# A change to a kernel

A Trainium2 kernel in raw Bass. Each change is traced through the code before it is run; then its result is given, and at the end why.

## The inputs

From the reference program:

~~~python
kernel_name = 'mk_conv_preact_d2_conv_nchw512_6231d8'
~~~

The reference program's inputs, by name, type and shape:

~~~text
x: float32 [16, 512, 32, 32]
L0_conv_q_w: float32 [512, 512]
L0_conv_kv_w: float32 [1024, 512]
L0_conv_dw_w: float32 [512, 1, 3, 3]
L0_conv_dw_b: float32 [512]
L0_conv_bn_gamma: float32 [512]
L0_conv_bn_beta: float32 [512]
L0_conv_bn_mean: float32 [512]
L0_conv_bn_var: float32 [512]
L0_conv_pw_w: float32 [512, 512, 1, 1]
L0_conv_pw_b: float32 [512]
L0_conv_proj_w: float32 [512, 512]
L0_conv_proj_b: float32 [512]
L0_conv_enh1_w: float32 [512, 512]
L0_conv_enh1_b: float32 [512]
L0_conv_enh2_w: float32 [512, 512]
L0_conv_enh2_b: float32 [512]
L1_conv_bias: float32 [512]
L1_conv_up_filter: float32 [12]
L1_conv_down_filter: float32 [12]
~~~

## The kernel

This version passes the check below. Parts that the changes do not touch are left out, as marked.

~~~python
from contextlib import ExitStack
import concourse.bass as bass
from concourse import mybir
F32 = mybir.dt.float32
F32R = mybir.dt.float32r
I32 = mybir.dt.int32
U32 = mybir.dt.uint32
ALU = mybir.AluOpType
ACT = mybir.ActivationFunctionType
AX = mybir.AxisListType
P = 128
B, C, H, W = 16, 512, 32, 32
N = H * W
CT = C // P
NT = N // P
HALF = 512
HEADS, POOL = 8, 7
AG = POOL * POOL
PAIR = 2 * AG
AGS = HEADS * AG
HD = C // HEADS
SCALE = float(HD) ** -0.5
GROUP = C // 32
# ... lines 24 to 30 left out
WH, WW = MR + 5, MC + 5
WIN_N = WH * WW
# ... lines 33 to 37 left out
ITEMS = len(PATCHES) // 2
STEPS = 2 * ITEMS
RING = 4
CHAIN_BEFORE, CHAIN_IMAGE = 36, 77
PCHAIN_BEFORE, PCHAIN_IMAGE = 24, 27
STAT1_AT, NORM1_AT, PAD1_AT = 1, 2, 8
# ... lines 44 to 49 stand in the diff
SECTION_ROWS = [(max(0, PATCHES[ps[0]][0] - 5), min(H, PATCHES[ps[-1]][0] - 5 + WH)) for ps in SECTION_PATCHES]
Z_AT = {ITEMS * pair + SECTION_PATCHES[z][-1] // 2 + 2: (pair, z) for pair in range(2) for z in range(3)}
Z_LAST = (1, 2)
def z_bank(pair, z, c):
    return 2 * ((3 * pair + z) % 2) + c
# ... lines 55 to 60 left out
def build(nc, x, wq, wk, wvT, pwT, projT, proj, w1T, w2T, dw_w, dw_b, bn_g, bn_b, bn_m, bn_v, pw_b,
          proj_b, enh1_b, enh2_b, bias, up_f, down_f, out, agent_dram, filt_dram):
    with ExitStack() as ctx:
# ... lines 64 to 69 left out
        def sem(name):
            return ctx.enter_context(nc.semaphore(name))
        w_q, w_k, w_vT, w_projT, w_p1 = [sb(n, [P, CT, C]) for n in ("w_q", "w_k", "w_vT", "w_projT", "w_p1")]
        w_2T_hl = sb("w_2T_hl", [P, 2, CT, C], F32R)
        ident = sb("ident", [P, P])
# ... lines 75 to 83 left out
        xin = sb("xin", [P, CT, N])
        xn, xn_r = overlay("xn", [P, CT, N])
        x2, x2_r = overlay("x2", [P, CT, N])
        reg_m, reg_m_r = overlay("reg_m", [P, HEADS // 2, C])
        m_hi = reg_m_r[0:PAIR]
        prep = reg_m[:].rearrange("p t c -> p (t c)")
        at_bd = prep[:, 0:AGS].rearrange("p (t a) -> p t a", a=PAIR)
        pooled, conv, ctmp = [prep[:, AGS + k * CT * AG:AGS + (k + 1) * CT * AG]
                              .rearrange("p (t i j) -> p t i j", i=POOL, j=POOL) for k in range(3)]
        MIX = AGS + 4 * CT * AG
        mix_out = prep[0:AG, MIX:MIX + C]
        mix_in = prep[:, MIX + C:MIX + C + CT * AG].rearrange("p (t i j) -> p t i j", i=POOL, j=POOL)
        pwo = prep[:, AGS + 3 * CT * AG:AGS + 4 * CT * AG].rearrange("p (t a) -> p t a", a=AG)
        xwin, reg_f = overlay("xwin", [P, RING, C])
        f_hi = reg_f[0:PAIR]
        reg_a, reg_a_r = overlay("reg_a", [P, NT * C + NT * AGS + 3 * CT * AGS])
        def part(start, *shape, of=reg_a):
            n = 1
            for k in shape:
                n *= k
            names = "abcd"[:len(shape)]
# ... lines 105 to 111 stand in the diff
        xpad = part(0, CT, len(COLS), BAND_N).rearrange("p t n (h w) -> p t n h w", w=WW)
        LOW = 2 * len(COLS) * BAND_N
        f_lo = part(LOW, CT, C, of=reg_a_r)[0:PAIR]
        m_lo = part(LOW + CT * C, CT, C, of=reg_a_r)[0:PAIR]
        m_tmp = part(LOW + 2 * CT * C, C)[0:PAIR]
        h1_tmp = part(LOW + 2 * CT * C, 2, HALF)
        pw_in, p1_in, w2_in = [part(k * CT * C, CT, C) for k in range(3)]
        reg_y, reg_y_r = overlay("reg_y", [P, 2 * CT * N])
        h1_hi = reg_y_r[:, 0:CT * N].rearrange("p (t n) -> p t n", t=CT)
        h1_lo = xn_r
# ... lines 122 to 128 stand in the diff
        cpad = reg_y[:, CPAD:CPAD + CT * (POOL + 2) ** 2].rearrange("p (t i j) -> p t i j", t=CT, i=POOL + 2)
        PWT = CPAD + CT * (POOL + 2) ** 2
        w_pwT = reg_y[:, PWT:PWT + CT * C].rearrange("p (t n) -> p t n", t=CT)
        ypt = reg_y[:, 0:RING * HALF].rearrange("p (s c) -> p s c", c=HALF)
        agg = sb("agg", [P, HEADS // 2, PAIR])
        ATI = PWT + CT * C
        at_in = reg_y[0:PAIR, ATI:ATI + CT * P].rearrange("p (t d) -> p t d", t=HEADS // 2)
        kmax = sb("kmax", [PAIR, HEADS // 2])
        ones = sb("ones", [P, 1])
        krec = sb("krec", [PAIR, HEADS // 2])
        qmax, qsum = sb("qmax", [P, 2, HEADS]), sb("qsum", [P, 2, HEADS])
# ... lines 140 to 148 left out
        frow = [x2[0:WIN_N, 2, 2 * MR * j:2 * MR * j + 2 * MR] for j in range(2)]
        fcol = [x2[0:WIN_N, 3, 2 * MC * j:2 * MC * j + 2 * MC] for j in range(2)]
        psum = ctx.enter_context(nc.psum_tensor("psum", [P, 8, HALF], F32))
        par_load, row_load = sem("par_load"), sem("row_load")
        p1_load, kq_load, v_load, proj_load, w2_load = [sem(n) for n in ("p1_load", "kq_load", "v_load", "proj_load", "w2_load")]
        f_store, f_load = sem("f_store"), sem("f_load")
        pool_setup = sem("pool_setup")
        w_split, pw_load = sem("w_split"), sem("pw_load")
        h1_full, h1_low = sem("h1_full"), sem("h1_low")
        f_low, m_high, m_low, qT_low = sem("f_low"), sem("m_high"), sem("m_low"), sem("qT_low")
        v_op, v_tap, v_p1, v_b1, v_dn, v_bias = [sem(n) for n in ("v_op", "v_tap", "v_p1", "v_b1", "v_dn", "v_bias")]
        pe_p1, pe_b1, pe_dn = sem("pe_p1"), sem("pe_b1"), sem("pe_dn")
        chain, pchain = sem("v_chain"), sem("pool_chain")
        x_first = [sem(f"x_first{t}") for t in range(CT)]
        x_loaded, x2_moved = sem("x_loaded"), sem("x2_moved")
        stat_ready, gstat_ready, norm_ready = sem("stat_ready"), sem("gstat_ready"), sem("norm_ready")
        stat1_ready, gstat1_ready, norm1_ready = sem("stat1_ready"), sem("gstat1_ready"), sem("norm1_ready")
        gs_read = [sem("gs0_read"), sem("gs1_read")]
        xn_ready, pool_ready, conv_ready = sem("xn_ready"), sem("pool_ready"), sem("conv_ready")
        pn_ready, mix_made, mix_ready, mix_stored, mix_loaded = (
            sem("pn_ready"), sem("mix_made"), sem("mix_ready"), sem("mix_stored"), sem("mix_loaded"))
# ... lines 170 to 176 stand in the diff
        xT_made = sem("xT_made")
        xT_ready = [sem("xT_ready_act"), sem("xT_ready_dve")]
        krec_ready = sem("krec_ready")
        sq_made, qsub_ready, qexp_ready, qrec_ready, qp_ready = (
            sem("sq_made"), sem("qsub_ready"), sem("qexp_ready"), sem("qrec_ready"), sem("qp_ready"))
        px_made, px_ready, agg_made, agg_ready = sem("px_made"), sem("px_ready"), sem("agg_made"), sem("agg_ready")
        f_made, f_ready, m_made, m_ready = sem("f_made"), sem("f_ready"), sem("m_made"), sem("m_ready")
        qT_made = sem("qT_made")
        qT_ready = [sem("qT_ready_act"), sem("qT_ready_dve")]
        h1_made, h1_ready, o_made, x2_ready = sem("h1_made"), sem("h1_ready"), sem("o_made"), sem("x2_ready")
        border_ready = sem("border_ready")
        xpad_ready = [sem("xpad_ready_act"), sem("xpad_ready_dve")]
        win_made, win_ready = sem("win_made"), sem("win_ready")
        up_made, relu_ready, up_read = sem("up_made"), sem("relu_ready"), sem("up_read")
        y_ready = sem("y_ready")
        z_made, z_ready = sem("z_made"), sem("z_ready")
# ... lines 193 to 200 left out
        def token_tile(nt):
            start = 2 * P * (nt // 2) + nt % 2
            return slice(start, start + 2 * P - 1, 2)
        def carry(eng, mine):
# ... lines 205 to 211 stand in the diff
        def _(sp):
            def load_x(i, first=False):
                for t in range(CT):
                    sp.dma_start(xin[:, t, :], x[i].rearrange("(t p) n -> t p n", p=P)[t])\
                        .then_inc(x_first[t] if first else x_loaded, 16)
            def load_pw():
                sp.dma_start(w_pwT, tiles(pwT)).then_inc(pw_load, 16)
            def mix_bounce(i):
                sp.wait_ge(mix_ready, i + 1)
                sp.dma_start(agent_dram[1].rearrange("(a c) -> a c", a=AG), mix_out).then_inc(mix_stored, 16)
                sp.wait_ge(mix_stored, 16 * i + 16)
                sp.dma_start(mix_in.rearrange("p t i j -> p t (i j)"),
                             agent_dram[1].rearrange("(t p a) -> p t a", t=CT, p=P)).then_inc(mix_loaded, 16)
            def agent_bounce(i, first=False):
                sp.wait_ge(pwo_ready, i + 1)
                sp.dma_start(agent_dram[0].rearrange("(t p a) -> p t a", t=CT, p=P), pwo).then_inc(at_stored, 16)
                sp.wait_ge(at_stored, 16 * i + 16)
                if not first:
                    sp.wait_ge(at_turned, i)
                for hh in range(2):
                    src = agent_dram[0].rearrange("(t h i d) -> h i t d", t=HEADS // 2, h=2, i=AG)[hh]
                    sp.dma_start(at_in[AG * hh:AG * hh + AG, :, HD * hh:HD * hh + HD], src).then_inc(at_loaded, 16)
            def store(b, pair, half):
                sp.wait_ge(z_ready, 12 * b + 6 * pair + (4 if half == 0 else 6))
                for c in range(2):
                    t = 2 * pair + c
                    sp.dma_start(out[b].rearrange("(t p) n -> t p n", p=P)[t, :, HALF * half:HALF * half + HALF],
                                 x2[:, t, HALF * half:HALF * half + HALF]).then_inc(x2_moved, 16)
            load_x(0, first=True)
# ... lines 241 to 251 stand in the diff
                sp.dma_start(filt_dram[j:j + 1, 16:16 + TAPS], row(f)).then_inc(f_store, 16)
            sp.wait_ge(f_store, 48)
            for j in range(2):
                for dst, start, steps in ((frow[j], 10, [[2, WH], [0, WW], [1, 2 * MR]]),
                                          (fcol[j], 2, [[0, WH], [2, WW], [1, 2 * MC]])):
                    sp.dma_start(dst,
                                 bass.AP(tensor=filt_dram.tensor, offset=FILT * j + start, ap=steps)).then_inc(f_load, 16)
# ... lines 259 to 264 stand in the diff
                    load_pw()
                store(b, 0, 0)
# ... lines 267 to 273 left out
            with sp.Fori(0, B - 1, 1) as b:
                image(b, True)
            image(B - 1, False)
            sp.wait_ge(x2_moved, 16 + 16 * 8 * B)
        @block.gpsimd
        def _(pool):
# ... lines 280 to 286 left out
            pool.memset(ident[:], 0.0)
# ... lines 288 to 309 left out
            def agent_conv(i, base):
# ... lines 311 to 329 left out
                for k in range(9):
                    win = cpad[:, :, k // 3:k // 3 + POOL, k % 3:k % 3 + POOL]
                    tap = tapw[:, :, k:k + 1].rearrange("p t (a b) -> p t a b", a=1).broadcast_to([P, CT, POOL, POOL])
# ... lines 333 to 338 left out
                tb = tapb[:].rearrange("p (t o) -> p t o", o=1).broadcast_to([P, CT, AG])
# ... lines 340 to 343 left out
            def image(b, ahead):
                links[0] = 0
                base = PCHAIN_BEFORE + PCHAIN_IMAGE * b
                for n in range(NT):
                    pool.wait_ge(qrec_ready, NT * b + n + 1)
# ... lines 349 to 355 stand in the diff
                            if k < NT - 1:
                                link(ins, base)
# ... lines 358 to 367 left out
                for i in range(8):
# ... lines 369 to 371 left out
                    pool.tensor_tensor(h1_lo[:, f, cs], h1_tmp[:, i % 2, :], h1_hi[:, f, cs].bitcast(F32), ALU.subtract)\
# ... lines 373 to 385 left out
        def _(act):
            def copy(out_, in_, scale=1.0):
                return act.activation(out_, in_, ACT.Copy, scale=scale)
            def norm_x(i, t):
                act.wait_ge(norm_ready, i + 1)
                act.activation(xn[:, t, :], xin[:, t, :], ACT.Identity, scale=rstd[0][:, t:t + 1],
                               bias=shift[0][:, t:t + 1]).then_inc(xn_ready, 1)
            def turn_agents(i):
                act.wait_ge(at_turned, i + 1)
# ... lines 395 to 401 stand in the diff
            for dst, src, loaded in ((pw_in, proj, p1_load), (p1_in, w1T, p1_load), (w_pwT, pwT, pw_load), (w_k[:], wk, kq_load),
                                     (w_q[:], wq, kq_load), (w_vT[:], wvT, v_load), (w_projT[:], projT, proj_load),
                                     (w2_in, w2T, w2_load)):
                act.dma_start(dst, tiles(src)).then_inc(loaded, 16)
# ... lines 406 to 412 stand in the diff
                    act.wait_ge(xT_made, NT * b + n + 1)
# ... lines 414 to 420 stand in the diff
                def q_exp(n):
                    act.wait_ge(qsub_ready, NT * b + n + 1)
# ... lines 423 to 455 stand in the diff
                    copy(f_hi[:, t, :], psum[0:PAIR, 4 + t, :], krec[:, t:t + 1]).then_inc(f_ready, 1)
                for t in range(1, 4):
                    act.wait_ge(m_made, 4 * b + t + 1)
                    copy(m_hi[:, t, :], psum[0:PAIR, t, :], krec[:, t:t + 1]).then_inc(m_high, 1)
                for i in range(8):
                    nh, f = i // 4, i % 4
                    act.wait_ge(h1_made, 8 * b + i + 1)
                    act.activation(h1_hi[:, f, HALF * nh:HALF * nh + HALF], psum[:, (4 + i) % 8, :], ACT.Relu,
                                   bias=b1p[:, f:f + 1]).then_inc(h1_ready, 1)
                def pad(t, n):
                    c0, at, cn = SPANS[n]
                    act.activation(xpad[:, t, n, 5:5 + H, at:at + cn],
                                   x2[:, t, :].rearrange("p (h w) -> p h w", h=H)[:, :, c0:c0 + cn],
                                   ACT.Identity, scale=rstd[1][:, t:t + 1], bias=shift[1][:, t:t + 1])\
# ... lines 470 to 473 left out
                def win_copy(s):
                    act.wait_ge(win_made, STEPS * b + s + 1)
                    copy(xwin[0:WIN_N, s % RING, :], psum[0:WIN_N, 4 + s % 2, :]).then_inc(win_ready, 1)
                def relu(s):
                    act.wait_ge(up_made, STEPS * b + s + 1)
                    act.activation(ypt[:, s % RING, :], psum[:, 6 + s % 2, :], ACT.Relu, scale=1.0 - SLOPE)\
# ... lines 480 to 483 left out
                for s in range(STEPS):
# ... lines 485 to 492 left out
                    if ahead:
                        if XN_AT <= s < XN_AT + CT:
                            norm_x(b + 1, s - XN_AT)
# ... lines 496 to 502 stand in the diff
                image(b, True)
            image(B - 1, False)
        @block.vector
        def _(dve):
# ... lines 507 to 513 left out
            def rsqrt(v, y, base, part=None):
                a, c = nt1[:, 0:v.shape[1]], nt2[:, 0:v.shape[1]]
                if part in (None, 0):
# ... lines 517 to 519 left out
                for step in range(1, 4):
                    if part in (None, step):
# ... lines 522 to 533 left out
            def group_norm(made, i, bank, which, tiles_, base, ready, part=None):
                n = len(tiles_)
                ts = slice(tiles_[0], tiles_[-1] + 1)
                if part in (None, 0):
# ... lines 538 to 542 left out
                    link(dve.scalar_tensor_tensor(nv[:, 0:n], gs[:, ts, 1], GN_EPS, nt1[:, 0:n], ALU.add, ALU.subtract), base)
                if part is None:
                    rsqrt(nv[:, 0:n], rstd[which][:, ts], base)
                elif 1 <= part <= 4:
                    rsqrt(nv[:, 0:n], rstd[which][:, ts], base, part - 1)
                if part in (None, NORM_PARTS - 1):
                    dve.scalar_tensor_tensor(shift[which][:, ts], gs[:, ts, 0], -1.0, rstd[which][:, ts], ALU.mult, ALU.mult)\
                        .then_inc(ready, 1)
            def pool_rows(i_img, i):
                r0, r1 = WIN[i]
                src = xin[:].rearrange("p t (h w) -> p t w h", h=H)[:, :, :, r0:r1]
                return dve.tensor_reduce(rowsum[:, :, i, :], src, AX.X, ALU.add)
            def pool_cols(j):
                c0, c1 = WIN[j]
                return dve.tensor_reduce(pooled.rearrange("p t i j -> p (t i) j")[:, :, j:j + 1],
                                         rowsum.rearrange("p t i w -> p (t i) w")[:, :, c0:c1], AX.X, ALU.add)
# ... lines 559 to 561 left out
            def pwo_copy(i, bank, first=False):
                dve.wait_ge(pw_ready, i + 1)
                if not first:
                    dve.wait_ge(at_loaded, 32 * i)
# ... lines 566 to 574 stand in the diff
                for half in range(2):
                    ins = bn_stats(xin, t, half)
# ... lines 577 to 589 left out
            link(dve.tensor_tensor(nt1, par[:, 0, :], par[:, 3, :], ALU.subtract), 0)
            link(dve.tensor_tensor(nt1, nt1, ny, ALU.mult), 0)
            link(dve.tensor_tensor(tapb[:], nt1, par[:, 2, :], ALU.add), 0)
            dve.tensor_tensor(tapw[:], tapw[:], ny.rearrange("p (t o) -> p t o", o=1).broadcast_to([P, CT, 9]),
# ... lines 594 to 601 left out
            for j, dst, gain in ((0, op_up[0:WIN_N, 0], 4.0), (0, op_up[0:WIN_N, 1], 4.0), (1, x2[0:WIN_N, 1, 0:PT_N], ROOT2)):
                ins = dve.scalar_tensor_tensor(
                    dst.rearrange("p (r s) -> p r s", r=2 * MR),
# ... lines 605 to 611 stand in the diff
            dve.wait_ge(pe_dn, 1)
            dve.tensor_copy(op_dn[:].rearrange("p a b -> p (a b)"), psum[:, 6, 0:WIN_N]).then_inc(v_dn, 1)
# ... lines 614 to 621 stand in the diff
                base = CHAIN_BEFORE + CHAIN_IMAGE * b
                def k_max(n):
                    dve.wait_ge(sT_ready, NT * b + n + 1)
                    ins = dve.tensor_tensor(kmax_run, pT[:, 0, :] if n == 1 else kmax_run, pT[:, n, :], ALU.max)
                    if n < NT - 1:
                        link(ins, base)
                    else:
# ... lines 629 to 646 stand in the diff
                                      ALU.subtract).then_inc(qsub_ready, 1)
                def q_sum(n):
                    dve.wait_ge(qexp_ready, NT * b + n + 1)
                    if n >= 2:
                        dve.wait_ge(qp_ready, NT * b + n - 1)
                    link(dve.tensor_reduce(qsum[:, n % 2, :].rearrange("p (h o) -> p h o", o=1),
                                           qp[:, n % 4, :].rearrange("p (h a) -> p h a", h=HEADS), AX.X, ALU.add), base)
                    dve.reciprocal(qsum[:, n % 2, :], qsum[:, n % 2, :]).then_inc(qrec_ready, 1)
                def qT_rest(n):
                    hi, src = qT_hi[0:PAIR, n], psum[0:PAIR, 6 + n % 2, :].rearrange("p (t n) -> p t n", t=4)
                    if n % 2:
                        dve.wait_ge(qT_made, NT * b + n + 1)
# ... lines 659 to 693 stand in the diff
                for hh in range(2):
# ... lines 695 to 702 stand in the diff
                    return dve.scalar_tensor_tensor(low[:, t, :], src, krec[:, t:t + 1], high[:, t, :].bitcast(F32),
                                                    ALU.mult, ALU.subtract)
                for t in range(4):
                    rest(f_lo, f_hi, psum[0:PAIR, 4 + t, :], t, f_ready, 4 * b + t + 1).then_inc(f_low, 1)
                dve.wait_ge(m_made, 4 * b + 1)
                link(dve.scalar_tensor_tensor(m_tmp, psum[0:PAIR, 0, :], krec[:, 0:1], m_bias[:], ALU.mult, ALU.add), base)
                link(dve.tensor_copy(m_hi[:, 0, :], m_tmp), base)
                link(dve.tensor_tensor(m_lo[:, 0, :], m_tmp, m_hi[:, 0, :].bitcast(F32), ALU.subtract), base, carried=False)
# ... lines 711 to 716 left out
                for t in range(1, 4):
                    rest(m_lo, m_hi, psum[0:PAIR, t, :], t, m_high, 3 * b + t).then_inc(m_low, 1)
# ... lines 719 to 752 left out
                def z_add(pair, z):
                    dve.wait_ge(z_made, 6 * b + 3 * pair + z + 1)
                    if z:
                        dve.wait_ge(z_ready, 12 * b + 6 * pair + 2 * z)
                    r0, r1 = SECTION_ROWS[z]
                    for c in range(2):
                        xs = x2[:, 2 * pair + c, W * r0:W * r1]
                        dve.tensor_tensor(xs, psum[:, z_bank(pair, z, c), 0:W * (r1 - r0)], xs, ALU.add).then_inc(z_ready, 1)
                for s in range(STEPS):
# ... lines 762 to 790 left out
                        mix_copy(b + 1, 0)
                    if s == PW_AT + 1:
# ... lines 793 to 800 stand in the diff
            image(B - 1, False)
        @block.tensor
        def _(pe):
            def mm(out_, lhsT, rhs, start, stop, **kw):
                return pe.matmul(out_, lhsT, rhs, start=start, stop=stop, **kw)
            def mm3(out_, a_hi, a_lo, b_hi, b_lo, first, last):
                mm(out_, a_hi, b_lo, first, False)
                mm(out_, a_lo, b_hi, False, False)
                return mm(out_, a_hi, b_hi, False, last)
            def group_stats(i, bank, tiles_, ready, made):
                pe.wait_ge(ready, i + 1)
                ts = slice(tiles_[0], tiles_[-1] + 1)
                mm(psum[:, bank, 0:2 * len(tiles_)], gmean[:], stat[:, ts, :].rearrange("p t s -> p (t s)"), True, True)\
                    .then_inc(made, 1)
            def mix(i, bank):
                pe.wait_ge(pn_ready, i + 1)
                for t in range(CT):
                    ins = mm(psum[0:AG, bank, P * t:P * t + P], pooled[:, t].rearrange("p i j -> p (i j)"), ident[:],
# ... lines 819 to 833 left out
            def fold_agents(i, prior):
                pe.wait_ge(at_ready, i + 1)
                for g in range(8):
# ... lines 837 to 841 left out
                    ins.then_inc(g_made, 1)
# ... lines 843 to 846 left out
            for m in range(CT):
                for k in range(CT):
                    ins = mm(psum[:, m, :], pw_in[:, k, P * m:P * m + P], p1_in[:, k, :], k == 0, k == CT - 1)
                ins.then_inc(pe_p1, 1)
            pe.wait_ge(par_load, 16 * 9)
            for m in range(CT):
                for k in range(CT):
                    ins = mm(psum[:, 6, m:m + 1], p1_in[:, k, P * m:P * m + P], par[:, 7, k:k + 1], k == 0, k == CT - 1)
# ... lines 855 to 858 left out
            pe.transpose(psum[:, 6, 0:WIN_N], x2[0:WIN_N, 1, 0:PT_N], ident[0:WIN_N, 0:WIN_N]).then_inc(pe_dn, 1)
# ... lines 860 to 863 left out
            def first_prior(g):
# ... lines 865 to 867 left out
                    pe.wait_ge(v_dn, 1)
# ... lines 869 to 875 stand in the diff
            pe.wait_ge(v_load, 16)
# ... lines 877 to 918 stand in the diff
                        pe.wait_ge(qT_low, NT * b + n - 1)
                    for t in range(4):
# ... lines 921 to 944 stand in the diff
                    ins = mm(psum[0:PAIR, 1, t:t + 1], ksum_run[:, PAIR * t:PAIR * t + PAIR], ones[:], True, True)
                ins.then_inc(ksum_made, 1)
                for t in range(4):
                    for k in range(CT):
# ... lines 949 to 964 stand in the diff
                    if i == 0:
# ... lines 966 to 969 left out
                    elif i == 4:
                        pe.wait_ge(m_low, 3 * b + 3)
                    ns, fs = slice(4 * nh, 4 * nh + 4), slice(P * f, P * f + P)
                    for t in range(4):
                        ins = mm3(psum[:, (4 + i) % 8, :], f_hi[:, t, fs], f_lo[:, t, fs],
                                  qT_hi[0:PAIR, ns, t, :], qT_lo[0:PAIR, ns, t, :], t == 0, t == 3)
                    ins.then_inc(h1_made, 1)
                for i in range(NT):
# ... lines 978 to 981 left out
                    for t in range(4):
                        mm3(bank, qT_hi[0:PAIR, i, t, :], qT_lo[0:PAIR, i, t, :], m_hi[:, t, :], m_lo[:, t, :], t == 0, False)
                    for k in range(CT):
                        ts = slice(P * i, P * i + P)
                        ins = mm3(bank, h1_hi[:, k, ts], h1_lo[:, k, ts], w_2T_hl[:, 0, k, :], w_2T_hl[:, 1, k, :],
# ... lines 987 to 991 left out
                def cut(s):
                    if s >= 2:
                        pe.wait_ge(win_ready, STEPS * b + s - 1)
                    pair, item = s // ITEMS, s % ITEMS
# ... lines 996 to 1002 left out
                def up(s):
# ... lines 1004 to 1006 left out
                    rows, pair = slice(0, WIN_N + 2), s // ITEMS
                    mm(psum[:, 6 + s % 2, :], op_up[:, pair, :], xwin[rows, s % RING, :], True, True).then_inc(up_made, 1)
                def down(s):
                    pe.wait_ge(y_ready, STEPS * b + s + 1)
                    pair, item = s // ITEMS, s % ITEMS
                    for j in range(2):
# ... lines 1013 to 1015 left out
                        if first and 3 * pair + z >= 2:
                            pe.wait_ge(z_ready, 12 * b + 2 * (3 * pair + z) - 2)
                        if first and (pair, z) == (0, 1):
                            pe.wait_ge(gs_read[1], 2 * b + 2)
                        if first and (pair, z) == (1, 0) and ahead:
                            pe.wait_ge(gs_read[0], b + 2)
                        if first and (pair, z) == (1, 1) and ahead:
                            pe.wait_ge(mix_ready, b + 2)
                        for c in range(2):
                            out_ = psum[:, z_bank(pair, z, c), :].rearrange("p (k l) -> p k l", l=W)[:, ks, ls]
                            at = P * (2 * j + c)
                            ins = mm(out_, ypt[:, s % RING, at:at + P], op_dn[:, ws, wl], first, last, skip_group_check=True)
                        if last:
                            ins.then_inc(z_made, 1)
                pe.wait_ge(border_ready, CT * b + 2)
                for j in range(2):
# ... lines 1032 to 1037 stand in the diff
                        pe.wait_ge(x2_ready, NT * b + NT)
                    if s + 2 == ITEMS:
# ... lines 1040 to 1063 left out
                if ahead:
                    def prior(g):
                        if g < 2:
                            pe.wait_ge(win_ready, STEPS * (b + 1))
# ... lines 1068 to 1074 stand in the diff
            image(B - 1, False)
def kernel(**inputs):
# ... lines 1077 to 1082 left out
    arrays = {
        "x": a("x").reshape(B, C, N),
        "wq": a("L0_conv_q_w"), "wk": kv[:C], "wvT": kv[C:].T,
        "pwT": a("L0_conv_pw_w").reshape(C, C).T,
        "projT": a("L0_conv_proj_w").T, "proj": a("L0_conv_proj_w"),
        "w1T": a("L0_conv_enh1_w").T, "w2T": a("L0_conv_enh2_w").T,
        "dw_w": a("L0_conv_dw_w").reshape(C, 9), "dw_b": a("L0_conv_dw_b"),
# ... lines 1090 to 1093 left out
        "bias": a("L1_conv_bias"), "up_f": a("L1_conv_up_filter")[::-1], "down_f": a("L1_conv_down_filter"),
# ... lines 1095 to 1104 left out
~~~

## The check

Each version is built for the chip and then run in the instruction-level simulator with its race detector on. The run must end, and the outputs must be finite and agree with the reference within bounds. A version can fail by a data race, a semaphore race, a deadlock, NaN or inf, wrong values, a read of memory that it has not written, or a refusal by the build. The simulator fills memory that was never written with NaN and refuses most reads of bytes that still belong to an earlier tile.

## Change 1, to the kernel above

~~~diff
--- before.py
+++ after.py
@@ -44,6 +44,7 @@
 BN_AT, ROWS_AT, STAT_AT, NORM_AT, XN_AT = 4, 12, 17, 18, 24
 MIX_AT, PW_AT, TURN_AT = 27, 42, 47
 NORM_PARTS = 6
+PX_BANKS = (0, 4, 5, 2)
 BANK_ROWS = HALF // W
 SECTION_OF = [0 if m - 5 + WH <= BANK_ROWS else 1 if m - 5 < BANK_ROWS else 2 for m, n in PATCHES]
 SECTION_PATCHES = [[p for p in range(len(PATCHES)) if SECTION_OF[p] == z] for z in range(3)]
@@ -105,7 +106,10 @@
             return of[:, start:start + n].rearrange(f"p ({' '.join(names)}) -> p {' '.join(names)}",
                                                        **dict(zip(names, shape)))
         xT, pT = part(0, NT, C), part(NT * C, NT, AGS)
-        pxT, g_k, g_q = [part(NT * (C + AGS) + k * CT * AGS, CT, AGS) for k in range(3)]
+        pxT = part(NT * (C + AGS), CT, AGS)
+        g_k_hi, g_q_hi = [part(NT * (C + AGS) + k * CT * AGS, CT, AGS, of=reg_a_r) for k in (1, 2)]
+        g_k_lo = reg_m_r[:].rearrange("p t c -> p (t c)")[:, AGS:AGS + CT * AGS].rearrange("p (t a) -> p t a", t=CT)
+        x_ring = [reg_f[:, 0:2], reg_f[:, 2:4], part(NT * (C + AGS), 2, C, of=reg_a_r)]
         BAND_N = PADH * WW
         XPAD = CT * len(COLS) * BAND_N
         xpad_run = part(0, CT, len(COLS), BAND_N)
@@ -122,7 +126,8 @@
         qT_hi = reg_y_r[:, CT * N:2 * CT * N].rearrange("p (n t s) -> p n t s", n=NT, t=4)
         qT_lo = x2_r[:].rearrange("p c (h t s) -> p (c h) t s", h=2, t=4)
         kmax_run, ksum_run = reg_y[:, 0:AGS], reg_y[:, AGS:2 * AGS]
-        qp = reg_y[:, 2 * N:2 * N + 4 * AGS].rearrange("p (s a) -> p s a", s=4)
+        qp = reg_y[:, 2 * AGS:6 * AGS].rearrange("p (s a) -> p s a", s=4)
+        g_q_lo = reg_y_r[:, 6 * AGS:(6 + CT) * AGS].rearrange("p (t a) -> p t a", t=CT)
         YPT = RING * HALF
         rowsum = reg_y[:, YPT:YPT + CT * POOL * W].rearrange("p (t i w) -> p t i w", t=CT, i=POOL)
         CPAD = YPT + CT * POOL * W
@@ -170,7 +175,9 @@
         pw_ready, pwo_ready = sem("pw_ready"), sem("pwo_ready")
         at_stored, at_loaded, at_turned, at_ready = sem("at_stored"), sem("at_loaded"), sem("at_turned"), sem("at_ready")
         g_made = sem("g_made")
-        g_ready = [sem("g_ready_dve"), sem("g_ready_act")]
+        g_high, g_low = sem("g_high"), sem("g_low")
+        x_high, x_low = sem("x_high"), sem("x_low")
+        bias_load = sem("bias_load")
         sk_made, sT_ready, kmax_run_ready = sem("sk_made"), sem("sT_ready"), sem("kmax_run_ready")
         kmax_turned, kmax_ready, kmax_spread = sem("kmax_turned"), sem("kmax_ready"), sem("kmax_spread")
         ksub_ready, kexp_ready, ksum_run_ready, ksum_made = sem("ksub_ready"), sem("kexp_ready"), sem("ksum_run_ready"), sem("ksum_made")
@@ -205,7 +212,8 @@
             k = carried[mine] % 8
             carried[mine] += 1
             eng.tensor_tensor(idle[mine][:, k:k + 1], ident[:, 0:1], ident[:, 1:2], ALU.mult)
-        ROW_LOADS = 1 + 2 * RING
+        def ring(n, k):
+            return x_ring[n % 3][:, k, :].rearrange("p (t s) -> p t s", t=CT)
         def flat(ap):
             return ap.rearrange("p t n -> p (t n)")
         @block.sync
@@ -241,11 +249,6 @@
             sp.wait_ge(pool_setup, 1)
             sp.dma_start(m_bias[0:AG, :], row(proj_b).broadcast_to([AG, C])).then_inc(row_load, 16)
             sp.dma_start(x2[0:AG, 0, 0:C], row(enh2_b).broadcast_to([AG, C])).then_inc(x2_moved, 16)
-            for pair in range(2):
-                half_bias = bias[2 * P * pair:2 * P * pair + 2 * P].rearrange("(a b n) -> a b n", a=1, b=1)
-                for k in range(RING):
-                    sp.dma_start(xwin[WIN_N + pair:WIN_N + pair + 1, k, :].rearrange("p (j c) -> p j c", j=2),
-                                 half_bias.broadcast_to([1, 2, 2 * P])).then_inc(row_load, 16)
             sp.dma_start(filt_dram, fzero).then_inc(f_store, 16)
             sp.wait_ge(f_store, 16)
             for j, f in enumerate((up_f, down_f)):
@@ -259,6 +262,11 @@
             mix_bounce(0)
             agent_bounce(0, first=True)
             def image(b, ahead):
+                sp.wait_ge(sq_made, NT * (b + 1))
+                for pair in range(2):
+                    sp.dma_start(xwin[WIN_N + pair:WIN_N + pair + 1].rearrange("p k (j c) -> p (k j) c", j=2),
+                                 bass.AP(tensor=bias.tensor, offset=2 * P * pair, ap=[[0, 2 * RING], [1, 2 * P]]))\
+                        .then_inc(bias_load, 16)
                 if ahead:
                     sp.wait_ge(x2_ready, 8 * b + 8)
                     load_x(b + 1)
@@ -349,7 +357,7 @@
                     e = qp[:, n % 4, :].rearrange("p (h a) -> p h a", h=HEADS)
                     r = qsum[:, n % 2, :].rearrange("p (h o) -> p h o", o=1).broadcast_to([P, HEADS, AG])
                     pool.tensor_tensor(e, e, r, ALU.mult).then_inc(qp_ready, 1)
-                    if n == 1:
+                    if n == NT - 1:
                         pool.wait_ge(kexp_ready, NT * b + NT)
                         for k in range(1, NT):
                             ins = pool.tensor_tensor(ksum_run, pT[:, 0, :] if k == 1 else ksum_run, pT[:, k, :], ALU.add)
@@ -395,7 +403,7 @@
                 copy(at_bd, psum[:, 1, 0:AGS].rearrange("p (t a) -> p t a", a=PAIR), SCALE).then_inc(at_ready, 1)
             def g_copy(i, g):
                 act.wait_ge(g_made, 8 * i + g + 1)
-                copy((g_k if g < CT else g_q)[:, g % CT, :], psum[:, 4 + g % 4, 0:AGS]).then_inc(g_ready[1], 1)
+                copy((g_k_hi if g < CT else g_q_hi)[:, g % CT, :], psum[:, 4 + g % 4, 0:AGS]).then_inc(g_high, 1)
             act.dma_start(tapw[:], dw_w.rearrange("(t p) k -> p t k", p=P)).then_inc(par_load, 16)
             for j, v in enumerate((dw_b, bn_g, bn_b, bn_m, bn_v, pw_b, enh1_b, proj_b)):
                 act.dma_start(par[:, j, :], cols(v)).then_inc(par_load, 16)
@@ -406,7 +414,7 @@
             for t in range(CT):
                 norm_x(0, t)
             turn_agents(0)
-            for g in range(1, 8, 2):
+            for g in range(8):
                 g_copy(0, g)
             def image(b, ahead):
                 def xT_copy(n):
@@ -414,7 +422,13 @@
                     copy(xT[:, n, :], psum[:, 4, :]).then_inc(xT_ready[0], 1)
                 def sT_copy(n):
                     act.wait_ge(sk_made, NT * b + n + 1)
-                    copy(pT[:, n, :], psum[:, n % 4, 0:AGS]).then_inc(sT_ready, 1)
+                    copy(pT[:, n, :], psum[:, n % 2, 0:AGS]).then_inc(sT_ready, 1)
+                def x_split(n):
+                    if n == 0:
+                        act.wait_ge(xn_ready, CT * (b + 1))
+                    if n >= 3:
+                        act.wait_ge(sq_made, NT * b + n - 2)
+                    copy(ring(n, 0), xn[:, :, token_tile(n)]).then_inc(x_high, 1)
                 def k_exp(n):
                     act.wait_ge(ksub_ready, NT * b + n + 1)
                     act.activation(pT[:, n, :], pT[:, n, :], ACT.Exp).then_inc(kexp_ready, 1)
@@ -423,33 +437,30 @@
                     act.activation(qp[:, n % 4, :], qp[:, n % 4, :], ACT.Exp).then_inc(qexp_ready, 1)
                 def px_copy(t):
                     act.wait_ge(px_made, 4 * b + t + 1)
-                    copy(pxT[:, t, :], psum[:, t, 0:AGS]).then_inc(px_ready, 1)
+                    copy(pxT[:, t, :], psum[:, PX_BANKS[t], 0:AGS]).then_inc(px_ready, 1)
                 def qT_copy(n):
                     act.wait_ge(qT_made, NT * b + n + 1)
                     copy(qT_hi[0:PAIR, n], psum[0:PAIR, 6, :].rearrange("p (t n) -> p t n", t=4))\
                         .then_inc(qT_ready[0], 1)
+                x_split(0)
                 for n in range(NT):
+                    if n + 1 < NT:
+                        x_split(n + 1)
                     sT_copy(n)
                     if n % 2 == 0:
                         xT_copy(n)
-                q_exp(0)
-                q_exp(1)
-                for n in range(NT):
+                    if n:
+                        q_exp(n - 1)
+                    if n >= 3 and n % 2:
+                        qT_copy(n - 3)
+                q_exp(7)
+                k_exp(0)
+                for n in range(1, NT):
                     k_exp(n)
-                q_exp(2)
-                q_exp(3)
-                px_copy(0)
-                qT_copy(0)
-                q_exp(4)
-                px_copy(1)
-                q_exp(5)
-                px_copy(2)
-                qT_copy(2)
-                q_exp(6)
-                px_copy(3)
-                q_exp(7)
-                qT_copy(4)
-                qT_copy(6)
+                    if n == 2:
+                        qT_copy(6)
+                for t in range(4):
+                    px_copy(t)
                 act.wait_ge(krec_ready, b + 1)
                 for t in range(4):
                     act.wait_ge(f_made, 4 * b + t + 1)
@@ -496,7 +507,7 @@
                         if s == TURN_AT:
                             turn_agents(b + 1)
                 if ahead:
-                    for g in range(1, 8, 2):
+                    for g in range(8):
                         g_copy(b + 1, g)
             act.wait_ge(v_b1, 1)
             with act.Fori(0, B - 1, 1) as b:
@@ -566,9 +577,11 @@
                 dve.tensor_tensor(pwo, psum[:, bank, 0:CT * AG].rearrange("p (t a) -> p t a", t=CT),
                                   par[:, 5, :].rearrange("p (t o) -> p t o", o=1).broadcast_to([P, CT, AG]), ALU.add)\
                     .then_inc(pwo_ready, 1)
-            def g_copy(i, g):
-                dve.wait_ge(g_made, 8 * i + g + 1)
-                dve.tensor_copy((g_k if g < CT else g_q)[:, g % CT, :], psum[:, 4 + g % 4, 0:AGS]).then_inc(g_ready[0], 1)
+            def g_rest(i, g):
+                dve.wait_ge(g_high, 8 * i + g + 1)
+                hi, lo = (g_k_hi, g_k_lo) if g < CT else (g_q_hi, g_q_lo)
+                dve.tensor_tensor(lo[:, g % CT, :], psum[:, 4 + g % 4, 0:AGS], hi[:, g % CT, :].bitcast(F32), ALU.subtract)\
+                    .then_inc(g_low, 1)
             dve.wait_ge(pool_setup, 1)
             for t in range(CT):
                 dve.wait_ge(x_first[t], 16)
@@ -605,7 +618,7 @@
                     frow[j].rearrange("p (r o) -> p r o", o=1).broadcast_to([WIN_N, 2 * MR, 2 * MC]), gain,
                     fcol[j].rearrange("p (o s) -> p o s", o=1).broadcast_to([WIN_N, 2 * MR, 2 * MC]), ALU.mult, ALU.mult)
             ins.then_inc(v_op, 1)
-            dve.wait_ge(row_load, 16 * ROW_LOADS)
+            dve.wait_ge(row_load, 16)
             dve.wait_ge(x2_moved, 16)
             dve.tensor_tensor(m_bias[0:AG, :], m_bias[0:AG, :], x2[0:AG, 0, 0:C], ALU.add).then_inc(v_bias, 1)
             pwo_copy(0, 5, first=True)
@@ -614,8 +627,8 @@
             dve.wait_ge(w2_load, 16)
             link(dve.tensor_copy(flat(w_2T_hl[:, 0]), flat(w2_in)), 0)
             dve.tensor_tensor(flat(w_2T_hl[:, 1]), flat(w2_in), flat(w_2T_hl[:, 0]).bitcast(F32), ALU.subtract).then_inc(w_split, 1)
-            for g in range(0, 8, 2):
-                g_copy(0, g)
+            for g in range(8):
+                g_rest(0, g)
             assert links[0] == CHAIN_BEFORE, ("CHAIN_BEFORE", links[0])
             def image(b, ahead):
                 links[0] = 0
@@ -629,18 +642,18 @@
                         ins.then_inc(kmax_run_ready, 1)
                 def k_max_end():
                     dve.wait_ge(kmax_turned, b + 1)
-                    dve.tensor_reduce(kmax[:], psum[0:PAIR, 6, :].rearrange("p (t n) -> p t n", t=4), AX.X, ALU.max)\
+                    dve.tensor_reduce(kmax[:], psum[0:PAIR, 0, :].rearrange("p (t n) -> p t n", t=4), AX.X, ALU.max)\
                         .then_inc(kmax_ready, 1)
                 def k_sub(n):
                     if n == 0:
                         dve.wait_ge(kmax_spread, b + 1)
-                    dve.tensor_tensor(pT[:, n, :], pT[:, n, :], psum[:, 7, 0:AGS], ALU.subtract).then_inc(ksub_ready, 1)
+                    dve.tensor_tensor(pT[:, n, :], pT[:, n, :], psum[:, 1, 0:AGS], ALU.subtract).then_inc(ksub_ready, 1)
                 def xT_copy(n):
                     dve.wait_ge(xT_made, NT * b + n + 1)
                     dve.tensor_copy(xT[:, n, :], psum[:, 5, :]).then_inc(xT_ready[1], 1)
                 def q_sub(n):
                     dve.wait_ge(sq_made, NT * b + n + 1)
-                    s = psum[:, 4 + n % 2, 0:AGS].rearrange("p (h a) -> p h a", h=HEADS)
+                    s = psum[:, 2 + n % 2, 0:AGS].rearrange("p (h a) -> p h a", h=HEADS)
                     link(dve.tensor_reduce(qmax[:, n % 2, :].rearrange("p (h o) -> p h o", o=1), s, AX.X, ALU.max), base)
                     dve.tensor_tensor(qp[:, n % 4, :].rearrange("p (h a) -> p h a", h=HEADS), s,
                                       qmax[:, n % 2, :].rearrange("p (h o) -> p h o", o=1).broadcast_to([P, HEADS, AG]),
@@ -659,35 +672,42 @@
                         dve.tensor_copy(hi, src).then_inc(qT_ready[1], 1)
                     dve.wait_ge(qT_ready[n % 2], 4 * b + n // 2 + 1)
                     dve.tensor_tensor(qT_lo[0:PAIR, n], src, hi.bitcast(F32), ALU.subtract).then_inc(qT_low, 1)
-                for n in range(1, NT):
-                    k_max(n)
+                def x_rest(n):
+                    dve.wait_ge(x_high, NT * b + n + 1)
+                    dve.tensor_tensor(ring(n, 1), xn[:, :, token_tile(n)], ring(n, 0).bitcast(F32), ALU.subtract)\
+                        .then_inc(x_low, 1)
+                x_rest(0)
+                for n in range(NT):
+                    if n + 1 < NT:
+                        x_rest(n + 1)
+                    if n:
+                        k_max(n)
                     if n % 2:
                         xT_copy(n)
-                q_sub(0)
-                k_max_end()
-                q_sub(1)
-                q_sum(0)
-                for n in range(NT):
-                    k_sub(n)
-                q_sum(1)
-                for n in range(2, 5):
-                    q_sub(n)
-                    if n > 2:
-                        q_sum(n - 1)
-                dve.wait_ge(x2_moved, 16 + 16 * 8 * b)
-                qT_rest(0)
-                qT_rest(1)
-                q_sub(5)
-                q_sum(4)
-                q_sub(6)
-                q_sum(5)
-                qT_rest(2)
-                qT_rest(3)
+                    if n == NT - 1:
+                        q_sub(6)
+                        k_max_end()
+                        q_sum(5)
+                    elif n:
+                        q_sub(n - 1)
+                        if n > 1:
+                            q_sum(n - 2)
+                    if n == 3:
+                        dve.wait_ge(x2_moved, 16 + 16 * 8 * b)
+                    if n >= 3:
+                        qT_rest(n - 3)
                 q_sub(7)
+                k_sub(0)
+                k_sub(1)
                 q_sum(6)
                 q_sum(7)
-                qT_rest(4)
                 qT_rest(5)
+                k_sub(2)
+                k_sub(3)
+                qT_rest(6)
+                for n in range(4, NT):
+                    k_sub(n)
+                qT_rest(7)
                 dve.wait_ge(ksum_made, b + 1)
                 dve.reciprocal(krec[:], psum[0:PAIR, 1, 0:CT]).then_inc(krec_ready, 1)
                 dve.wait_ge(agg_made, b + 1)
@@ -695,8 +715,6 @@
                     r, c = slice(HD * hh, HD * hh + HD), slice(AG * hh, AG * hh + AG)
                     ins = dve.tensor_copy(agg[r, :, c], psum[r, 0, 0:AGS].rearrange("p (t a) -> p t a", a=PAIR)[:, :, c])
                 ins.then_inc(agg_ready, 1)
-                qT_rest(6)
-                qT_rest(7)
                 dve.wait_ge(krec_ready, b + 1)
                 def rest(low, high, src, t, ready, n):
                     dve.wait_ge(ready, n)
@@ -793,8 +811,8 @@
                         pwo_copy(b + 1, 0)
                 z_add(*Z_LAST)
                 if ahead:
-                    for g in range(0, 8, 2):
-                        g_copy(b + 1, g)
+                    for g in range(8):
+                        g_rest(b + 1, g)
                     assert links[0] == CHAIN_IMAGE, ("CHAIN_IMAGE", links[0])
             with dve.Fori(0, B - 1, 1) as b:
                 image(b, True)
@@ -869,7 +887,7 @@
                 if g == 3:
                     pe.wait_ge(mix_ready, 1)
                 if g >= 4:
-                    pe.wait_ge(g_ready[g % 2], (g - 4) // 2 + 1)
+                    pe.wait_ge(g_low, g - 3)
             fold_agents(0, first_prior)
             pe.wait_ge(v_bias, 1)
             pe.wait_ge(w_split, 1)
@@ -877,42 +895,47 @@
             pe.wait_ge(proj_load, 16)
             def image(b, ahead):
                 def k_scores(n):
-                    if n >= 4:
-                        pe.wait_ge(sT_ready, NT * b + n - 3)
+                    if n >= 2:
+                        pe.wait_ge(sT_ready, NT * b + n - 1)
+                    pe.wait_ge(x_low, NT * b + n + 1)
                     for k in range(CT):
-                        ins = mm(psum[:, n % 4, 0:AGS], xn[:, k, P * n:P * n + P], g_k[:, k, :], k == 0, k == CT - 1)
+                        ins = mm3(psum[:, n % 2, 0:AGS], ring(n, 0)[:, k, :], ring(n, 1)[:, k, :],
+                                  g_k_hi[:, k, :], g_k_lo[:, k, :], k == 0, k == CT - 1)
                     ins.then_inc(sk_made, 1)
                 def turn_max():
                     pe.wait_ge(kmax_run_ready, b + 1)
                     for t in range(4):
-                        ins = pe.transpose(psum[0:PAIR, 6, P * t:P * t + P], kmax_run[:, PAIR * t:PAIR * t + PAIR], ident[:])
+                        ins = pe.transpose(psum[0:PAIR, 0, P * t:P * t + P], kmax_run[:, PAIR * t:PAIR * t + PAIR], ident[:])
                     ins.then_inc(kmax_turned, 1)
                 def spread_max():
                     pe.wait_ge(kmax_ready, b + 1)
                     for t in range(4):
-                        ins = mm(psum[:, 7, PAIR * t:PAIR * t + PAIR], kmax[:, t:t + 1].broadcast_to([PAIR, P]),
+                        ins = mm(psum[:, 1, PAIR * t:PAIR * t + PAIR], kmax[:, t:t + 1].broadcast_to([PAIR, P]),
                                  ident[0:PAIR, 0:PAIR], True, True)
                     ins.then_inc(kmax_spread, 1)
                 def turn_x(n):
                     if n >= 2:
                         pe.wait_ge(xT_ready[n % 2], 4 * b + n // 2)
                     for k in range(CT):
-                        ins = pe.transpose(psum[:, 4 + n % 2, P * k:P * k + P], xn[:, k, P * n:P * n + P], ident[:])
+                        ins = pe.transpose(psum[:, 4 + n % 2, P * k:P * k + P], xn[:, k, token_tile(n)], ident[:])
                     ins.then_inc(xT_made, 1)
                 def q_scores(n):
-                    if n < 2:
-                        pe.wait_ge(xT_ready[n % 2], 4 * b + 4)
-                    else:
+                    if n >= 2:
                         pe.wait_ge(qsub_ready, NT * b + n - 1)
                     for k in range(CT):
-                        ins = mm(psum[:, 4 + n % 2, 0:AGS], xn[:, k, token_tile(n)], g_q[:, k, :], k == 0, k == CT - 1)
+                        ins = mm3(psum[:, 2 + n % 2, 0:AGS], ring(n, 0)[:, k, :], ring(n, 1)[:, k, :],
+                                  g_q_hi[:, k, :], g_q_lo[:, k, :], k == 0, k == CT - 1)
                     ins.then_inc(sq_made, 1)
-                def aggregate_x(t):
-                    if t == 0:
-                        pe.wait_ge(kexp_ready, NT * b + NT)
-                    for n in range(NT):
-                        ins = mm(psum[:, t, 0:AGS], xT[:, n, P * t:P * t + P], pT[:, n, :], n == 0, n == NT - 1)
-                    ins.then_inc(px_made, 1)
+                def aggregate_x(n):
+                    pe.wait_ge(kexp_ready, NT * b + n + 1)
+                    if n == 0:
+                        for j in range(2):
+                            pe.wait_ge(xT_ready[j], 4 * b + 4)
+                        pe.wait_ge(qsub_ready, NT * b + NT - 1)
+                    for t in range(CT):
+                        ins = mm(psum[:, PX_BANKS[t], 0:AGS], xT[:, n, P * t:P * t + P], pT[:, n, :], n == 0, n == NT - 1)
+                        if n == NT - 1:
+                            ins.then_inc(px_made, 1)
                 def turn_q(n):
                     pe.wait_ge(qp_ready, NT * b + n + 1)
                     if n >= 2:
@@ -921,24 +944,24 @@
                         ins = pe.transpose(psum[0:PAIR, 6 + n % 2, P * t:P * t + P],
                                            qp[:, n % 4, PAIR * t:PAIR * t + PAIR], ident[:])
                     ins.then_inc(qT_made, 1)
-                for j in range(2):
-                    pe.wait_ge(g_ready[j], 4 * (b + 1))
+                pe.wait_ge(g_low, 8 * (b + 1))
                 pe.wait_ge(xn_ready, CT * (b + 1))
                 for n in range(NT):
                     k_scores(n)
                     turn_x(n)
-                q_scores(0)
+                    if n:
+                        q_scores(n - 1)
+                    if n >= 3:
+                        turn_q(n - 3)
                 turn_max()
-                q_scores(1)
+                q_scores(7)
+                turn_q(5)
                 spread_max()
-                q_scores(2)
-                q_scores(3)
-                for t in range(CT):
-                    aggregate_x(t)
-                    turn_q(t)
-                    q_scores(4 + t)
-                turn_q(4)
-                turn_q(5)
+                turn_q(6)
+                for n in range(NT):
+                    aggregate_x(n)
+                    if n == 1:
+                        turn_q(7)
                 pe.wait_ge(px_ready, 4 * b + 4)
                 pe.wait_ge(ksum_run_ready, b + 1)
                 for t in range(4):
@@ -949,16 +972,16 @@
                         ins = mm(psum[:, 0, PAIR * t:PAIR * t + PAIR], w_vT[:, k, P * t:P * t + P],
                                  pxT[:, k, PAIR * t:PAIR * t + PAIR], k == 0, k == CT - 1)
                 ins.then_inc(agg_made, 1)
-                turn_q(6)
-                turn_q(7)
                 pe.wait_ge(agg_ready, b + 1)
                 for t in range(4):
                     if t == 0:
-                        pe.wait_ge(qsub_ready, NT * b + NT)
+                        pe.wait_ge(px_ready, 4 * b + 4)
                     if t >= 2:
                         pe.wait_ge(qT_low, NT * b + NT - 2 + t - 1)
                     mm(psum[0:PAIR, 4 + t, :], agg[:, t, :], w_p1[:, t, :], True, True).then_inc(f_made, 1)
                 for t in range(4):
+                    if t == 3:
+                        pe.wait_ge(qsub_ready, NT * b + NT)
                     mm(psum[0:PAIR, t, :], agg[:, t, :], w_projT[:, t, :], True, True).then_inc(m_made, 1)
                 for i in range(8):
                     nh, f = i // 4, i % 4
@@ -1032,6 +1055,7 @@
                     pe.wait_ge(xpad_ready[j], 2 * len(COLS) * b + len(COLS))
                 cut(0)
                 cut(1)
+                pe.wait_ge(bias_load, 32 * (b + 1))
                 up(0)
                 for s in range(STEPS + 1):
                     if s == 0:
@@ -1068,7 +1092,7 @@
                         elif g < 4:
                             pe.wait_ge(up_read, STEPS * (b + 1))
                         else:
-                            pe.wait_ge(g_ready[g % 2], 4 * (b + 1) + (g - 4) // 2 + 1)
+                            pe.wait_ge(g_low, 8 * (b + 1) + g - 3)
                     fold_agents(b + 1, prior)
             with pe.Fori(0, B - 1, 1) as b:
                 image(b, True)
~~~

### Trace

1. Hunks in order.
 - `PX_BANKS = (0, 4, 5, 2)` is new.
 - `g_k`/`g_q` split into hi and lo: hi in reg_a, `g_k_lo` in reg_m, `g_q_lo` in reg_y. `x_ring` has three slots: two in reg_f (xwin) and one on pxT.
 - `qp` moves to 2*AGS..6*AGS.
 - Semaphores: `g_ready` goes; `g_high`, `g_low`, `x_high`, `x_low`, `bias_load` come.
 - SP: the bias rows are loaded per image after `sq_made`.
 - Pool: the k sum moves from n==1 to n==NT-1.
 - ACT: eight `g_copy`, new `x_split`, sT banks n%2, reordered loop.
 - DVE: `g_rest`, `x_rest`, max in bank 0, spread in bank 1, q scores in banks 2/3, reordered; `row_load` wait is 16.
 - PE: three-term products, `aggregate_x(n)` outermost over n, `turn_q` in the first loop, new waits.

2. Layout, with AGS = 392 and CT*AGS = 1568. reg_a: xT, pT fill 0..7232; pxT 7232..8800; g_k_hi to 10368; g_q_hi to 11936, exactly the declared 4096+3136+4704. Ring slot 2 needs 1024 floats of pxT's 1568. reg_m holds 2048; g_k_lo is 392..1960, clear of `at_bd` (0..392). reg_y: kmax_run 0..392, ksum_run to 784, qp to 2352, g_q_lo to 3920, below qT_hi at 4096. No tensor grows.

3. Does g_k_lo destroy something live? It covers pooled, conv, ctmp, pwo, mix_out and mix_in. Its writer follows `g_high`, hence `g_made`, hence `at_ready`. That comes after the DMA that read pwo (`at_stored`, awaited by SP before the reload), and after the mix and convolution that fed pwo. m_hi overwrites it only after `m_made`, issued by PE after all k_scores; matmuls complete in program order by the Trainium skill's tensor engine page. It stays intact while needed.

4. g_q_lo covers part of rowsum, cpad and part of w_pwT. These feed pooling, convolution and pointwise product, all upstream of agents and `g_made`. Does `load_pw` strike it? SP first waits `x2_ready, 8*b+8`, later than q_scores(7). h1_hi writes need `h1_made`, later too. qp at 784..2352 overlaps ypt 0..2048, but q_sub of the next image needs `sq_made`, which PE raises after all down matmuls. Each overlap has an order.

5. Ring reuse. Slots for n = 0..7 are 0,1,2,0,1,2,0,1. x_split(3) waits `sq_made` 8b+1: q_scores(0) has finished, after k_scores(0). x_split(7) waits 8b+5, covering n = 4. x_rest(n) follows x_high, inheriting that order, and PE waits `x_low` n+1. pxT is written only after px_made, with every slot-2 reader past. Can x_split(0) of the next image hit xwin while `up` reads? ACT has passed `relu(s)`, whose wait on `up_made` covers every step. The closing fact is that ACT itself issues both.

6. Bias rows. Ring writes cover all 128 partitions, so the rows die each image. SP reloads after `sq_made, NT*(b+1)`, so the last slot-1 read (n = 7) is over. f_hi uses partitions 0..97 and win_copy 0..WIN_N; the old resident bias had to survive both. The DMA destination is [1,8,256], 2048 elements; its source [[0,8],[1,256]] also has 2048. The frow loads likewise pair a 2-D destination with a 3-D pattern. Two DMAs add 32, and PE waits 32*(b+1) before up(0), so only full completion meets it. `row_load` now has one DMA, 16. This is settled.

7. Scores loop. Both k and q now use token_tile(n), and turn_x uses it too, so pT and xT pair the same tokens; max and sum over k do not care about order. mm3 begins with start at k==0 and stops at k==3. Bank n%2: k_scores(2) waits sT_ready 8b+1. Bank 2+n%2: q_scores(2) waits qsub_ready 8b+1. turn_q(2) waits qT_low 8b+1 for bank 6. At image start, g_low 8(b+1) follows DVE's z_add and bank reads and ACT's g copies.

8. qp slot: q_sub(4) waits q_scores(4), in PE trip 5 after turn_q(0) of trip 3 (and turn_q(1) of trip 4); slot 0 is free. q_sub(7) follows turn_q(3). The moved `x2_moved` wait stands at n==3 before qT_rest(0), the first x2 writer.

9. Deadlock, middle trip n = 4. ACT x_split(5) needs q_scores(2), PE trip 3. That needs qsub 8b+1, DVE trip 1. DVE x_rest(5), k_max(4), q_sub(3) need PE trip 4, whose k_scores(4) uses x_rest(4) from DVE trip 3. q_sum(2) needs q_exp(2), ACT trip 3. turn_q(1) needs q_sum(1), DVE trip 3. No cycle.

10. Last trip and tail. PE trip 7 ends with turn_q(4): q_sum(4) came in DVE trip 6, qT_rest(2) in trip 5. turn_max needs k_max(7), ahead of q_sub(6) and k_max_end on DVE. turn_q(5) needs q_sum(5), after k_max_end, which needs only turn_max. spread_max then frees k_sub(0). qT_rest(4) needs qT_copy(4), ACT after q_exp(6), fed by q_sub(6). turn_q(6) needs q_sum(6), after k_sub(1), after spread_max. qT_rest(6) waits qT_copy(6), after k_exp(2), whose k_sub(2) precedes it. turn_q(7) needs q_sum(7) and qT_rest(5), both earlier. It sits after aggregate_x(1), needing k_exp(1) only. The pool's sum, now after n = 7's multiply, cannot hold turn_q back. The chain ends.

11. Aggregate banks. Bank 0: k_max_end read it before kmax_spread and the first kexp. Banks 4, 5: both xT_ready at 4b+4. Bank 2: qsub_ready 8b+7 covers q_sub(6); q_sub(7) uses bank 3. Bank 1 is still read by k_sub, so it is avoided. The four interleaved groups have separate banks, so no `first_mm` clears another's bits by the Trainium skill's PSUM page. Later: ksum in bank 1 follows all kexp through the pool; f banks 4, 5 follow px_ready, 6 and 7 follow qT_low 8b+7 and 8b+8; m bank 1 follows the reciprocal through agg_ready, bank 2 px_ready, bank 3 qsub 8b+8.

12. g banks: ACT reads, then DVE after g_high; PE at g≥4 waits g_low g-3 for the same bank. Links are unchanged: six in k_max, eight each in q_sub and q_sum. F32R views are written as F32R by ACT and DVE and read through bitcast for the subtraction. GpSimd gains no PSUM operand.

13. Unseen: the pool's border memset and the end of SP's image; nothing printed conflicts with them. The riskiest new access is the ring inside xwin, which erases bias; it closes by the `sq_made` wait on SP and `pe.wait_ge(bias_load, 32 * (b + 1))`. No fault was found, so the forecast is a pass.

Verdict before the run: it passes the check (chance of passing: 80 in 100).

### Result

The version passed the check.

## Why change 1 passed

A near version deadlocked:

~~~text
DeadlockException: Deadlock detected!
simulate(): machine quiescent with 9 timeline(s) still parked — deadlock:
  Core 0: PE waits for PL, PL waits for ACT, ACT waits for PE.
  The program has branches, so an instruction said to be still to come may never run.
  Core 0: PE is stuck at I-3498 (EventSemaphore, just before kernel.py:944): qp_ready (Sem181) is 2 and must be >= 3. PL I-306 (TensorTensor, kernel.py:359) adds 1 on each pass of its loop, and PL is stuck in that loop at I-314; 15 more instructions would add to it.
[cut]
~~~

From that version to this one:

~~~diff
--- before.py
+++ after.py
@@ -358,5 +358,5 @@
                     r = qsum[:, n % 2, :].rearrange("p (h o) -> p h o", o=1).broadcast_to([P, HEADS, AG])
                     pool.tensor_tensor(e, e, r, ALU.mult).then_inc(qp_ready, 1)
-                    if n == 1:
+                    if n == NT - 1:
                         pool.wait_ge(kexp_ready, NT * b + NT)
                         for k in range(1, NT):
~~~

The weakest place is the Pool queue. Its softmax multiplies raise `qp_ready`, and its k sum waits `pool.wait_ge(kexp_ready, NT * b + NT)`. The change puts `turn_q(n - 3)` inside the scores loop, while `spread_max()` comes after that loop. `k_sub(0)` waits `kmax_spread`, and every `k_exp` needs its `k_sub`. So all eight exponentials lie behind `turn_q(2)`, which PE issues in trip 5 and which needs `qp_ready` 3 when b = 0.

The line that keeps it right is `if n == NT - 1:`: Pool issues all eight multiplies before it waits for the exponentials.

With `if n == 1:`, the only differing line, Pool stops after two multiplies. The message agrees: `qp_ready` "is 2 and must be >= 3", PE waits for PL, PL for ACT, ACT for PE. ACT's own wait is cut; likely it is `qT_copy(2)` in trip 5, which needs `turn_q(2)`.

The kernel before the change could use `n == 1`: its `turn_q(0)` followed `aggregate_x(0)`, which waited for all eight `kexp_ready`, and `spread_max()` came before any `turn_q`.

The deciding rule, that an in-order queue parked at a wait issues nothing behind it, shows in the message and in the code's order.

The trace in hindsight. Step 10 decided it: the k sum "cannot hold turn_q back" once it follows the multiply of n = 7, with `spread_max` ahead of `k_sub(0)`.

Step 9 has one false detail: "x_rest(5), k_max(4), q_sub(3) need PE trip 4". For `x_rest(5)` the need is `x_split(5)`, whose `sq_made` 8b+3 is raised by `q_scores(2)` in trip 3. The no-cycle finding stands.

Step 5 leans on `relu(s)` calls in left-out lines. Step 6 guesses that the old bias rows lay outside `f_hi`; `WIN_N` has no printed value. The simulator pass settles these doubts, and step 13's border memset, for the simulator only; nothing was run on a chip.

To carry over. When a reschedule moves consumers ahead of a late stage, check every in-order producer queue for a wait on that stage placed before the increments those consumers need; here, count the `qp_ready` increments Pool can issue before its `kexp_ready` wait.
